# A change to a kernel

A Trainium2 kernel in Tile for eight cores. Each change is traced through the code before it is run; then its result is given, and at the end why.

## The inputs

From the reference program:

~~~python
kernel_name = 'mk_conv_seq_d2_conv_nchw512_r2_c874f6'
~~~

The reference program's inputs, by name, type and shape, before any split over the cores:

~~~text
x: bfloat16 [4, 256, 32, 32]
L0_conv_gn_w: bfloat16 [256]
L0_conv_gn_b: bfloat16 [256]
L0_conv_wq: bfloat16 [256, 256]
L0_conv_bq: bfloat16 [256]
L0_conv_wk: bfloat16 [256, 256]
L0_conv_bk: bfloat16 [256]
L0_conv_wv: bfloat16 [256, 256]
L0_conv_bv: bfloat16 [256]
L0_conv_wo: bfloat16 [256, 256]
L0_conv_bo: bfloat16 [256]
L1_conv_wb: bfloat16 [32, 256]
L1_conv_bb: bfloat16 [32]
L1_conv_wc: bfloat16 [32, 256]
L1_conv_bc: bfloat16 [32]
L1_conv_wd: bfloat16 [256, 256]
L1_conv_bd: bfloat16 [256]
L1_conv_alpha: bfloat16 [1]
L1_conv_beta: bfloat16 [1]
~~~

## The kernel

This version passes the check below.

~~~python
import numpy as np
import ml_dtypes
import concourse.tile as tile
from concourse import bass, mybir
from concourse.libnrt import PhysicalAddress, get_dma_mask_from_physical, logical_to_physical_core_id
BF = mybir.dt.bfloat16
F32 = mybir.dt.float32
AF = mybir.ActivationFunctionType
ALU = mybir.AluOpType
AX = mybir.AxisListType
ET = mybir.EngineType
EPS = 1e-5
def input_shard_spec():
    return {"x": (("core_a", "core_b"), None, None, None)}
def _phys(arm, rank):
    base = arm.logical - arm.logical % 8
    p = logical_to_physical_core_id(base + rank, arm.node_id_4, trn_type="TRN2")
    return PhysicalAddress.from_phys(p, node_id=arm.node_id_4), p
def kernel(tc, ins, outs):
    nc = tc.nc
    PE, ACT, DVE, POOL, SP = nc.tensor, nc.scalar, nc.vector, nc.gpsimd, nc.sync
    cst_np = np.concatenate(
        [np.eye(128), np.kron(np.eye(16), np.ones((8, 8))) / 8.0], axis=1
    ).astype(ml_dtypes.bfloat16)
    cst_d = nc.inline_tensor(cst_np, name="cst_c")
    with (
        tc.sbuf_pool(name="w", bufs=1) as wp,
        tc.sbuf_pool(name="work", bufs=2) as kp,
        tc.psum_pool(name="ps", bufs=2) as pp,
        tc.manual_schedule(engines={ET.PE, ET.Activation, ET.DVE, ET.SP, ET.Pool}),
    ):
        body(tc, nc, ins, outs[0], cst_d, wp, kp, pp, PE, ACT, DVE, POOL, SP)
def body(tc, nc, ins, out, cst_d, wp, kp, pp, PE, ACT, DVE, POOL, SP):
    def W(shape, dt, name):
        return wp.tile(list(shape), dt, name=name)
    def psT(shape=(128, 1024), dt=BF):
        return pp.tile(list(shape), dt, name="T", tag="T")
    def psO(shape=(128, 512), dt=F32):
        return pp.tile(list(shape), dt, name="O", tag="O")
    def psS():
        return pp.tile([128, 1024], F32, name="S", tag="S")
    x_sb = W([128, 2, 1024], BF, "x_sb")
    fcx = [W([128, 4, 128], BF, "fcx0"), W([128, 4, 128], BF, "fcx1")]
    fdx = [W([128, 4, 512], BF, "fdx0"), W([128, 4, 512], BF, "fdx1")]
    x1T = fdx[0][:, :, 256:512]
    x1To = fdx[1][:, :, 256:512]
    gA = W([128, 8, 2, 256], BF, "gA")
    gB = W([128, 8, 256], BF, "gB")
    gC = W([128, 8, 256], BF, "gC")
    cc_cm = tc.collective(
        replica_groups=[list(range(8))],
        shared_outs=[fcx[1][:], fdx[1][:], gA[:], gB[:], gC[:]],
        sems=19,
    )
    cc = cc_cm.__enter__()
    warm = W([128, 512], BF, "warm")
    DVE.memset(warm[:], 0.0)
    ACT.preload_act_table_set("natural_log_exp_and_others")
    xv = ins["x"][0].rearrange("(t p) h w -> p t (h w)", p=128)
    for t in range(2):
        for hh in range(2):
            SP.dma_start(out=x_sb[:, t, hh * 512 : hh * 512 + 512], in_=xv[:, t, hh * 512 : hh * 512 + 512])
    def wload(eng, name):
        t = W([128, 2, 256], BF, name)
        eng.dma_start(out=t[:], in_=ins[name][:, :].rearrange("(t p) c -> p t c", p=128))
        return t
    def row(ap):
        return ap.rearrange("(t p) -> t p", t=1)
    wk = wload(SP, "L0_conv_wk")
    wq = wload(SP, "L0_conv_wq")
    cst = W([128, 256], BF, "cst")
    SP.dma_start(out=cst[:], in_=cst_d[:, :])
    eye = cst[:, 0:128]
    va = W([6, 128], BF, "va")
    for i, n in enumerate(["L0_conv_gn_w", "L0_conv_gn_b", "L0_conv_bq"]):
        POOL.dma_start(out=va[2 * i : 2 * i + 2, :], in_=ins[n][:].rearrange("(t p) -> t p", p=128))
    vb = W([5, 128], BF, "vb")
    POOL.dma_start(out=vb[0:1, 0:32], in_=row(ins["L1_conv_bb"][:]))
    for i, n in enumerate(["L0_conv_bv", "L1_conv_bd"]):
        POOL.dma_start(out=vb[2 * i + 1 : 2 * i + 3, :], in_=ins[n][:].rearrange("(t p) -> t p", p=128))
    wo = wload(SP, "L0_conv_wo")
    wv = wload(SP, "L0_conv_wv")
    bo_row = W([1, 256], BF, "bo_row")
    ab = W([1, 2], BF, "ab")
    SP.dma_start(out=bo_row[:], in_=row(ins["L0_conv_bo"][:]))
    SP.dma_start(out=ab[:, 0:1], in_=row(ins["L1_conv_alpha"][:]))
    SP.dma_start(out=ab[:, 1:2], in_=row(ins["L1_conv_beta"][:]))
    wd = wload(SP, "L1_conv_wd")
    wbc = W([64, 256], BF, "wbc")
    SP.dma_start(out=wbc[0:32, :], in_=ins["L1_conv_wb"][:, :])
    SP.dma_start(out=wbc[32:64, :], in_=ins["L1_conv_wc"][:, :])
    halfv = DVE.partition_id() % 2
    halfp = POOL.partition_id() % 2
    ones = W([1, 128], BF, "ones")
    DVE.memset(ones[:], 1.0)
    mone = W([128, 1], F32, "mone")
    POOL.memset(mone[:], -1.0)
    ws = psS()
    for _ in range(8):
        PE.matmul(ws[:, 0:512], lhsT=warm[:, 0:128], rhs=warm[:], start=True, stop=True)
    grp = W([128, 128], F32, "grp")
    st = W([128, 4, 6], F32, "st")
    m0 = W([128, 2], F32, "m0")
    mv = W([128, 2, 2], F32, "mv")
    sa = W([128, 2], F32, "sa")
    junk = W([128, 512], BF, "junk")
    xT = W([128, 8, 256], BF, "xT")
    def sqm(m):
        DVE.scalar_tensor_tensor(out=m[:, 1:2], in0=m[:, 0:1], scalar=m[:, 0:1], in1=m[:, 1:2], op0=ALU.mult, op1=ALU.add)
    DVE.bn_stats(out=st[:, 0, :], in_=x_sb[:, 0, 0:512])
    ACT.activation(out=junk[:], in_=x_sb[:, 0, 512:1024], func=AF.Copy, scale=1.0 / 1024, accum_out=sa[:, 0:1])
    ACT.activation(out=junk[:], in_=x_sb[:, 0, 512:1024], func=AF.Square, scale=1.0 / 32, accum_out=sa[:, 1:2])
    DVE.bn_stats(out=st[:, 2, :], in_=x_sb[:, 1, 0:512])
    DVE.bn_aggr(out=m0[:], in_=st[:, 0, :])
    DVE.bn_stats(out=st[:, 3, :], in_=x_sb[:, 1, 512:1024])
    sqm(m0[:])
    DVE.bn_aggr(out=mv[:, 1, :], in_=st[:, 2:4, :].rearrange("p a b -> p (a b)"))
    DVE.scalar_tensor_tensor(out=mv[:, 0, :], in0=m0[:], scalar=0.5, in1=sa[:], op0=ALU.mult, op1=ALU.add)
    sqm(mv[:, 1, :])
    ACT.copy(out=grp[:], in_=cst[:, 128:256])
    MT = W([128, 2, 256], BF, "MT")
    MTs = [W([128, 256], BF, "MTs0"), W([128, 256], BF, "MTs1")]
    mps = psS()[:].rearrange("p (a b) -> p a b", a=2)
    for t in range(2):
        for o in range(2):
            PE.matmul(mps[:, t, 0:256], lhsT=wq[:, o, t * 128 : t * 128 + 128], rhs=wk[:, o, :], start=o == 0, stop=o == 1)
    ACT.mul(out=MT[:], in_=mps[:, :, 0:256], mul=1.0 / 16.0)
    gps = psO((128, 8))
    g4 = gps[:, 0:4].rearrange("p (a b) -> p a b", b=2)
    PE.matmul(gps[:, 0:4], lhsT=grp[:], rhs=mv[:].rearrange("p a b -> p (a b)"), start=True, stop=True)
    vps = psT((128, 16))
    PE.transpose(vps[:, 0:6], va[:], eye[0:6, 0:6])
    xtp = [psT(), None]
    def xtr(t):
        for b in range(8):
            PE.transpose(xtp[t][:, b * 128 : b * 128 + 128], x_sb[:, t, b * 128 : b * 128 + 128], eye)
    xtr(0)
    def wtr(w, tp):
        for o in range(2):
            for t in range(2):
                PE.transpose(tp[:, t, o * 128 : o * 128 + 128], w[:, o, t * 128 : t * 128 + 128], eye)
    wop = psO((128, 2, 256), BF)
    wtr(wo, wop)
    gm = W([128, 2], F32, "gm")
    var = W([128, 2], F32, "var")
    nm2 = W([128, 2], F32, "nm2")
    lv = W([128, 2], F32, "lv")
    rstd = W([128, 2], F32, "rstd")
    vc = W([128, 6], F32, "vc")
    vd = W([128, 5], F32, "vd")
    gw16 = W([128, 2], F32, "gw16")
    bq16 = W([128, 2], BF, "bq16")
    gbb = W([128, 2], BF, "gbb")
    DVE.tensor_copy(out=gm[:], in_=g4[:, :, 0])
    DVE.tensor_scalar(out=gw16[:], in0=vps[:, 0:2], scalar1=1.0 / 16, scalar2=None, op0=ALU.mult)
    DVE.scalar_tensor_tensor(out=nm2[:], in0=gm[:], scalar=-1.0, in1=gm[:], op0=ALU.mult, op1=ALU.mult)
    DVE.tensor_scalar(out=bq16[:], in0=vps[:, 4:6], scalar1=1.0 / 16, scalar2=None, op0=ALU.mult)
    DVE.scalar_tensor_tensor(out=var[:], in0=g4[:, :, 1], scalar=EPS, in1=nm2[:], op0=ALU.add, op1=ALU.add)
    DVE.tensor_copy(out=gbb[:], in_=vps[:, 2:4])
    DVE.tensor_copy(out=vc[:], in_=vps[:, 0:6])
    im = ACT.mul(out=MTs[0][:], in_=mps[:, 0, 0:256], mul=gw16[:, 0:1])
    ACT.activation(out=lv[:], in_=var[:], func=AF.Ln)
    ACT.activation(out=rstd[:], in_=lv[:], func=AF.Exp, scale=-0.5)
    im2 = DVE.tensor_scalar(out=MTs[1][:], in0=mps[:, 1, 0:256], scalar1=gw16[:, 1:2], scalar2=None, op0=ALU.mult)
    tc.declare_no_dep(im2.ins, im.ins, reason="separate PSUM banks")
    for t in range(2):
        cs = slice(t * 128, t * 128 + 128)
        for o in range(2):
            PE.matmul(gps[:, 4 + t : 5 + t], lhsT=wk[:, o, cs], rhs=bq16[:, o : o + 1], start=o == 0, stop=False)
        for o in range(2):
            PE.matmul(gps[:, 4 + t : 5 + t], lhsT=MT[:, o, cs], rhs=gbb[:, o : o + 1], start=False, stop=o == 1)
    POOL.tensor_copy(out=vb[0:1, 32:128].rearrange("p (a b) -> p a b", b=32), in_=vb[0:1, 0:32].rearrange("p (a b) -> p a b", a=1).to_broadcast([1, 3, 32]))
    PE.transpose(vps[:, 6:11], vb[:], eye[0:5, 0:5])
    uw = W([128, 2], F32, "uw")
    DVE.tensor_copy(out=uw[:], in_=gps[:, 4:6])
    DVE.tensor_copy(out=vd[:], in_=vps[:, 6:11])
    xtp[1] = psT()
    xtr(1)
    woT = W([128, 2, 256], BF, "woT")
    ACT.copy(out=woT[:], in_=wop[:])
    z = W([128, 2, 512], BF, "z")
    def mkz(b):
        for t in range(2):
            DVE.tensor_scalar(
                out=z[:, t, b * 256 : b * 256 + 256], in0=x_sb[:, t, bass.ds(halfv * 512 + b * 256, 256)],
                scalar1=gm[:, t : t + 1], scalar2=rstd[:, t : t + 1], op0=ALU.subtract, op1=ALU.mult,
            )
    mkz(0)
    s = W([128, 2], F32, "s")
    us = W([128, 2], F32, "us")
    DVE.tensor_tensor(out=s[:], in0=rstd[:], in1=vc[:, 0:2], op=ALU.mult)
    DVE.tensor_tensor(out=us[:], in0=uw[:], in1=s[:], op=ALU.mult)
    u = [W([128, 512], BF, "u0"), W([128, 512], BF, "u1")]
    def mku(b):
        qs = slice(b * 256, b * 256 + 256)
        ups = [psO((128, 256)), psO((128, 256))]
        for k in range(2):
            for t in range(2):
                PE.matmul(ups[t][:], lhsT=MTs[k][:, t * 128 : t * 128 + 128], rhs=z[:, k, qs], start=k == 0, stop=k == 1)
        ACT.activation(out=u[0][:, qs], in_=ups[0][:], func=AF.Identity, scale=s[:, 0:1], bias=us[:, 0:1])
        DVE.tensor_scalar(out=u[1][:, qs], in0=ups[1][:], scalar1=uw[:, 1:2], scalar2=s[:, 1:2], op0=ALU.add, op1=ALU.mult)
    mku(0)
    mkz(1)
    M2 = W([128, 2, 256], BF, "M2")
    M2s = W([128, 2, 256], BF, "M2s")
    ps = psS()[:, 0:512].rearrange("p (a b) -> p a b", a=2)
    for t in range(2):
        for m in range(2):
            PE.matmul(ps[:, t, :], lhsT=wv[:, m, t * 128 : t * 128 + 128], rhs=woT[:, m, :], start=m == 0, stop=m == 1)
    ACT.copy(out=M2[:], in_=ps)
    for t in range(2):
        ACT.mul(out=M2s[:, t, :], in_=ps[:, t, :], mul=s[:, t : t + 1])
    tb = W([128, 2], F32, "tb")
    tbc = W([128, 4, 128], BF, "tbc")
    POOL.tensor_tensor(out=tb[:], in0=gm[:], in1=s[:], op=ALU.mult)
    POOL.tensor_tensor(out=tb[:], in0=vc[:, 2:4], in1=tb[:], op=ALU.subtract)
    for t in range(2):
        POOL.tensor_copy(out=tbc[:, t, :], in_=tb[:, t : t + 1].to_broadcast([128, 128]))
    for t in range(2):
        POOL.tensor_copy(out=tbc[:, 2 + t, :], in_=vd[:, 1 + t : 2 + t].to_broadcast([128, 128]))
    S = [None] * 4
    nm = [None] * 4
    P = [None] * 4
    l = [None] * 4
    r = [None] * 4
    pt = [None] * 4
    y0 = [None] * 4
    nh = [None] * 4
    fps = [None] * 4
    def sS(i, split=False):
        S[i] = psS()
        q = slice(i * 128, i * 128 + 128)
        if split:
            nh[i] = kp.tile([128, 2], F32, name="nh")
        for hh in range(2):
            ks = slice(hh * 512, hh * 512 + 512)
            for t in range(2):
                im = PE.matmul(S[i][:, ks], lhsT=u[t][:, q], rhs=x_sb[:, t, ks], start=t == 0, stop=t == 1)
                if split and hh:
                    tc.declare_no_dep(im.ins, ir.ins, reason="separate PSUM banks")
            if split:
                ir = DVE.tensor_reduce(out=nh[i][:, hh : hh + 1], in_=S[i][:, ks], axis=AX.X, op=ALU.max, negate=True)
        if split:
            mnh(i)
    def mx(i):
        nm[i] = kp.tile([128, 1], F32, name="nm", bufs=4)
        DVE.tensor_reduce(out=nm[i][:], in_=S[i][:], axis=AX.X, op=ALU.max, negate=True)
    def mnh(i):
        nm[i] = kp.tile([128, 1], F32, name="nm", bufs=4)
        DVE.tensor_tensor(out=nm[i][:], in0=nh[i][:, 0:1], in1=nh[i][:, 1:2], op=ALU.min)
    def mxe(i, e):
        if e == 0:
            nh[i] = kp.tile([128, 2], F32, name="nh")
        im = DVE.tensor_reduce(
            out=nh[i][:, e : e + 1], in_=S[i][:, e * 512 : e * 512 + 512], axis=AX.X, op=ALU.max, negate=True
        )
        if e == 1:
            mnh(i)
        return im
    def ex(i):
        P[i] = kp.tile([128, 1024], BF, name="P")
        l[i] = kp.tile([128, 1], F32, name="l", bufs=4)
        ACT.activation(out=P[i][:], in_=S[i][:], func=AF.Exp, bias=nm[i][:, 0:1], accum_out=l[i][:])
    def rc(i, eng=None):
        r[i] = kp.tile([128, 1], F32, name="r", bufs=4)
        if eng is POOL:
            POOL.tensor_tensor(out=r[i][:], in0=l[i][:], in1=mone[:], op=ALU.pow)
        else:
            DVE.reciprocal(out=r[i][:], in_=l[i][:])
    def sT(i, mode="D"):
        if mode in ("S", "AA"):
            tps = [psT((128, 512)), psT((128, 512))]
        else:
            tp = psT()
            tps = [tp[:, 0:512], tp[:, 512:1024]]
        for j in range(8):
            PE.transpose(tps[j // 4][:, (j % 4) * 128 : (j % 4) * 128 + 128], P[i][:, j * 128 : j * 128 + 128], eye)
        if mode in ("S", "AA"):
            pts = [kp.tile([128, 512], BF, name="pa"), kp.tile([128, 512], BF, name="pb")]
            (DVE.tensor_copy if mode == "S" else ACT.copy)(out=pts[0][:], in_=tps[0][:])
            ACT.copy(out=pts[1][:], in_=tps[1][:])
        else:
            p2 = kp.tile([128, 1024], BF, name="pt")
            (DVE.tensor_copy if mode == "D" else ACT.copy)(out=p2[:], in_=tp[:])
            pts = [p2[:, 0:512], p2[:, 512:1024]]
        pt[i] = [pts[j // 4][:, (j % 4) * 128 : (j % 4) * 128 + 128] for j in range(8)]
    def sPV(i, mid=None):
        o = psO((128, 2, 128))
        for ct in range(2):
            if ct and mid:
                mid()
            for j in range(8):
                PE.matmul(o[:, ct, :], lhsT=xT[:, j, ct * 128 : ct * 128 + 128], rhs=pt[i][j], start=j == 0, stop=j == 7)
        y0[i] = kp.tile([128, 2, 128], BF, name="y0")
        ACT.copy(out=y0[i][:], in_=o[:])
    def sX(i):
        o = psO((128, 256))
        for ct in range(2):
            PE.matmul(o[:], lhsT=y0[i][:, ct, :], rhs=M2s[:, ct, :], start=ct == 0, stop=ct == 1)
        DVE.scalar_tensor_tensor(out=x1T[:, i, :], in0=o[:], scalar=r[i][:, 0:1], in1=xres[:, i, :], op0=ALU.mult, op1=ALU.add)
    x1 = W([128, 2, 512], BF, "x1")
    fb = W([128, 512], BF, "fb")
    def sTr(i):
        tp = psT((128, 2, 128))
        for t in range(2):
            PE.transpose(tp[:, t, :], x1T[:, i, t * 128 : t * 128 + 128], eye)
        (DVE.tensor_copy if i % 2 else ACT.copy)(out=x1[:, :, i * 128 : i * 128 + 128], in_=tp[:])
    def sF(i):
        q = slice(i * 128, i * 128 + 128)
        if i < 2:
            o = psS()
            fps[i] = [o[:, 0:128], o[:, 128:256], o[:, 512:768]]
        else:
            o = psO() if i == 2 else psT((128, 512), F32)
            fps[i] = [o[:, 0:128], o[:, 128:256], o[:, 256:512]]
        for k in range(2):
            for t in range(2):
                PE.matmul(fps[i][k], lhsT=wbT[:, t, 1 - k], rhs=x1[:, t, q], start=t == 0, stop=t == 1)
        for t in range(2):
            PE.matmul(fps[i][2], lhsT=x1[:, t, q], rhs=wdT[:, t, :], start=t == 0, stop=t == 1)
    def evc(i):
        ACT.copy(out=fcx[0][:, i, :], in_=fps[i][0])
    def evd(i):
        ACT.copy(out=fdx[0][:, i, 0:256], in_=fps[i][2])
    def evb(i):
        ACT.activation(out=fb[:, i * 128 : i * 128 + 128], in_=fps[i][1], func=AF.Identity, bias=vd[:, 0:1])
    sS(0, True)
    ACT.copy(out=xT[:, :, 0:128], in_=xtp[0][:].rearrange("p (a b) -> p a b", b=128))
    mku(1)
    DVE.tensor_copy(out=xT[:, :, 128:256], in_=xtp[1][:].rearrange("p (a b) -> p a b", b=128))
    sS(1)
    ex(0)
    mx(1)
    c2p = psO((128, 260))
    PE.matmul(c2p[:, 256:258], lhsT=ones[:], rhs=ab[:], start=True, stop=True)
    PE.matmul(c2p[:, 0:256], lhsT=ones[:], rhs=bo_row[:], start=True, stop=False)
    for m in range(2):
        PE.matmul(c2p[:, 0:256], lhsT=tbc[:, 2 + m, :], rhs=woT[:, m, :], start=False, stop=False)
    for m in range(2):
        PE.matmul(c2p[:, 0:256], lhsT=tbc[:, m, :], rhs=M2[:, m, :], start=False, stop=m == 1)
    c2c = W([128, 260], F32, "c2c")
    abv = c2c[:, 256:258]
    ACT.copy(out=c2c[:, 0:258], in_=c2p[:, 0:258])
    abd = W([128, 2], F32, "abd")
    POOL.tensor_scalar(out=abd[:], in0=vd[:, 3:5], scalar1=abv[:, 0:1], scalar2=None, op0=ALU.mult)
    xres = W([128, 4, 256], F32, "xres")
    for i in range(4):
        POOL.tensor_tensor(out=xres[:, i, :], in0=xT[:, bass.ds(halfp * 4 + i, 1), :].rearrange("p a b -> p (a b)"), in1=c2c[:, 0:256], op=ALU.add)
    wdT = W([128, 2, 256], BF, "wdT")
    wdp = psO((128, 2, 256), BF)
    wtr(wd, wdp)
    rc(0)
    DVE.tensor_scalar(out=wdT[:], in0=wdp[:], scalar1=abv[:, 0:1], scalar2=None, op0=ALU.mult)
    sT(0)
    ex(1)
    sS(2)
    mx(2)
    rc(1)
    wbT = W([128, 2, 2, 128], BF, "wbT")
    tp = psO((128, 2, 64), BF)
    for t in range(2):
        PE.transpose(tp[:, t, :], wbc[:, t * 128 : t * 128 + 128], eye[0:64, 0:64])
    for t in range(2):
        DVE.tensor_copy(
            out=wbT[:, t].rearrange("p a (r k) -> p a r k", r=4),
            in_=tp[:, t, :].rearrange("p (a r k) -> p a r k", a=2, r=1).to_broadcast([128, 2, 4, 32]),
        )
    sT(1)
    sS(3)
    ex(2)
    mx(3)
    rc(2)
    sPV(0)
    sT(2)
    sX(0)
    ex(3)
    rc(3)
    sPV(1)
    sTr(0)
    sT(3)
    sX(1)
    sPV(2)
    sPV(3, lambda: sX(2))
    sTr(1)
    sF(0)
    evc(0)
    evd(0)
    sX(3)
    sTr(2)
    sF(1)
    evc(1)
    evd(1)
    evb(0)
    evb(1)
    sTr(3)
    sF(2)
    evc(2)
    sF(3)
    evc(3)
    evd(2)
    evd(3)
    evb(2)
    evb(3)
    A = psO((128, 2, 256))
    def attn(src, i, first=False, last=False):
        for ct in range(2):
            PE.matmul(A[:, ct, :], lhsT=src[:, i, ct * 128 : ct * 128 + 128], rhs=src[:, i, :], start=first and ct == 0, stop=last and ct == 1)
    S[0], S[1] = psS(), psS()
    nodep = []
    def s1(i, c0, c1, hh, k0, k1, g):
        q = slice(i * 128, i * 128 + 128)
        rows = slice(32 * g, 32 * g + 32)
        return PE.matmul(S[i][:, c0 * 128 : c1 * 128], lhsT=fb[rows, q], rhs=fcx[hh][rows, k0:k1, :], start=True, stop=True, tile_position=(32 * g, 0))
    def s1e(e):
        for hh in range(2):
            for i in range(2):
                im = s1(i, 4 * e + 2 * hh, 4 * e + 2 * hh + 2, hh, 2 * e, 2 * e + 2, 2 * e + i)
                if e:
                    tc.declare_no_dep(im.ins, nodep[i].ins, reason="separate PSUM banks")
    kmap = {i: [(0, 0), (0, 1), (1, 0), (1, 1), (0, 2), (0, 3), (1, 2), (1, 3)] for i in range(2)}
    kmap.update({i: [(0, 0), (0, 1), (0, 2), (0, 3), (1, 0), (1, 1), (1, 2), (1, 3)] for i in range(2, 4)})
    for arm in tc.SwitchCoreId([ET.Pool], n=256):
        rank = arm.logical % 8
        pa, p = _phys(arm, rank ^ 1)
        mask = get_dma_mask_from_physical(arm.pa.phys, p)
        for k, i in ((0, 0), (1, 0), (0, 1), (1, 1), (0, 2), (0, 3), (1, 2), (1, 3)):
            ex_t = (fcx, fdx)[k]
            cc.remote_dma(ex_t[1][:, i, :], ex_t[0][:, i, :], remote_sem=cc.sems[4 * k + i], pid=pa.pnc, routing_id=pa.rid, dma_engine_mask=mask)
    for i in range(4):
        cc.wait_inc(cc.sems[i], 16, acquire=[fcx[1][:, i, :]])
    for i in range(4):
        cc.wait_inc(cc.sems[4 + i], 16, acquire=[fdx[1][:, i, :]])
    s1e(0)
    for i in range(4):
        attn(x1T, i, first=i == 0)
    nodep.append(mxe(0, 0))
    nodep.append(mxe(1, 0))
    s1e(1)
    for i in range(4):
        attn(x1To, i, last=i == 3)
    x2 = W([128, 2, 512], F32, "x2")
    def mkx2(g):
        for t in range(2):
            POOL.tensor_scalar(
                out=x2[:, t, g * 256 : g * 256 + 256], in0=x1[:, t, g * 256 : g * 256 + 256],
                scalar1=2.0, scalar2=abd[:, t : t + 1], op0=ALU.mult, op1=ALU.add,
            )
    def evG(dst, G, ot, g):
        DVE.scalar_tensor_tensor(out=dst, in0=G, scalar=1.0, in1=x2[:, ot, g * 256 : g * 256 + 256], op0=ALU.mult, op1=ALU.add)
    mkx2(0)
    def pn(i):
        Pn = kp.tile([128, 1024], BF, name="Pn")
        rc(i)
        DVE.tensor_scalar(out=Pn[:], in0=P[i][:], scalar1=r[i][:, 0:1], scalar2=None, op0=ALU.mult)
        P[i] = Pn
    def pv1(G, i, ot, first, last):
        for j in range(8):
            hh, k = kmap[i][j]
            PE.matmul(
                G[:, (i % 2) * 128 : (i % 2) * 128 + 128], lhsT=fdx[hh][:, k, ot * 128 : ot * 128 + 128],
                rhs=pt[i][j], start=first and j == 0, stop=last and j == 7,
            )
    def attx(G, g, ot, start, stop):
        gs = slice(g * 256, g * 256 + 256)
        for dt in range(2):
            PE.matmul(G, lhsT=attT[:, dt, ot * 128 : ot * 128 + 128], rhs=x1[:, dt, gs], start=start and dt == 0, stop=stop and dt == 1)
    mxe(0, 1)
    ex(0)
    mxe(1, 1)
    ex(1)
    mn = W([128, 2], F32, "mn")
    DVE.tensor_reduce(out=mn[:], in_=A[:], axis=AX.X, op=ALU.min)
    G = psO((128, 2, 256))
    def dummy(n):
        for _ in range(n):
            PE.matmul(G[:].rearrange("p a b -> p (a b)"), lhsT=warm[:, 0:128], rhs=warm[:], start=True, stop=True)
    dummy(2)
    pn(0)
    S[2], S[3] = psS(), psS()
    for h in range(2):
        s1(2, 4 * h, 4 * h + 4, h, 0, 4, h)
    mx(2)
    E = W([128, 2, 256], BF, "E")
    la = W([128, 2], F32, "la")
    def mkE(ct):
        ACT.activation(out=E[:, ct, :], in_=A[:, ct, :], func=AF.Exp, bias=mn[:, ct : ct + 1], scale=-1.0, accum_out=la[:, ct : ct + 1])
    dummy(1)
    mkE(0)
    sT(0, "S")
    mkE(1)
    for h in range(2):
        s1(3, 4 * h, 4 * h + 4, h, 0, 4, 2 + h)
    dummy(2)
    pn(1)
    ra = W([128, 2], F32, "ra")
    DVE.reciprocal(out=ra[:], in_=la[:])
    ex(2)
    mx(3)
    En = W([128, 2, 256], BF, "En")
    for ct in range(2):
        POOL.tensor_scalar(out=En[:, ct, :], in0=E[:, ct, :], scalar1=ra[:, ct : ct + 1], scalar2=abv[:, 1:2], op0=ALU.mult, op1=ALU.mult)
    mkx2(1)
    pv1(G[:, 0], 0, 0, True, False)
    sT(1, "S")
    ex(3)
    pv1(G[:, 1], 0, 1, False, False)
    tp = psT((128, 2, 256))
    for ct in range(2):
        for t in range(2):
            PE.transpose(tp[:, t, ct * 128 : ct * 128 + 128], En[:, ct, t * 128 : t * 128 + 128], eye)
    attT = W([128, 2, 256], BF, "attT")
    DVE.tensor_copy(out=attT[:], in_=tp[:])
    pn(2)
    pv1(G[:, 0], 1, 0, False, False)
    pv1(G[:, 1], 1, 1, False, False)
    attx(G[:, 0], 0, 0, False, False)
    attx(G[:, 1], 0, 1, False, True)
    sT(2, "AA")
    pn(3)
    for ot in range(2):
        evG(gA[:, 0, ot], G[:, ot], ot, 0)
    sT(3, "S")
    G1 = [psS()[:, 0:256], psS()[:, 0:256]]
    for ot in range(2):
        attx(G1[ot], 1, ot, True, False)
        pv1(G1[ot], 2, ot, False, False)
        pv1(G1[ot], 3, ot, False, True)
        evG((gB, gC)[ot][:, 0], G1[ot], ot, 1)
    ov = out[:, :, :, :].rearrange("b (t p) (f g h) w -> p t b f g (h w)", p=128, f=2, g=2)
    for arm in tc.SwitchCoreId([ET.Pool, ET.SP], n=256):
        rank = arm.logical % 8
        if rank:
            pa, p = _phys(arm, 0)
            mask = get_dma_mask_from_physical(arm.pa.phys, p)
            for k, gt in enumerate([gA, gB, gC]):
                sem = cc.sems[7 + rank if k == 0 else 13 + 2 * k + rank // 4]
                cc.remote_dma(gt[:, rank], gt[:, 0], remote_sem=sem, pid=pa.pnc, routing_id=pa.rid, dma_engine_mask=mask)
        else:
            def inc(ranks):
                return sum(bin(get_dma_mask_from_physical(_phys(arm, rr)[1], arm.pa.phys)).count("1") for rr in ranks)
            for rr in (0, 1, 3, 5, 4, 7, 2, 6):
                if rr:
                    cc.wait_inc(cc.sems[7 + rr], inc([rr]), acquire=[gA[:, rr]])
                SP.dma_start(out=ov[:, :, rr // 2, rr % 2, 0], in_=gA[:, rr])
            for k, gt in ((1, gB), (2, gC)):
                for far in range(2):
                    rs = slice(far * 4, far * 4 + 4)
                    bs = slice(far * 2, far * 2 + 2)
                    cc.wait_inc(cc.sems[13 + 2 * k + far], inc(range(max(1, far * 4), far * 4 + 4)), acquire=[gt[:, rs]])
                    for f in range(2):
                        SP.dma_start(out=ov[:, k - 1, bs, f, 1], in_=gt[:, rs].rearrange("p (b f) n -> p f b n", f=2)[:, f])
    cc_cm.__exit__(None, None, None)
~~~

## The check

Each version is built for the chip and then run in the instruction-level simulator with its race detector on. The run must end, and the outputs must be finite and agree with the reference within bounds. A version can fail by a data race, a semaphore race, a deadlock, NaN or inf, wrong values, a read of memory that it has not written, or a refusal by the build. The simulator fills memory that was never written with NaN and refuses most reads of bytes that still belong to an earlier tile. Tile gives a tile its slot at its first write; tiles of one tag take their slots in the order in which the code first writes them, while other ready work may be reordered; a deadlock over slots is found when the kernel is built. The race detector takes semaphore waits and drains, with what follows from them, as order. Queue order serves between TensorE's matmuls and transposes, except in the row-tile case below; on another engine it does not order a compute instruction's write after an earlier compute instruction's read, whatever the distance. It also counts as data races, when nothing orders them, two engines on one PSUM bank and 32-partition quadrant, reads included; two matmuls from different row tiles of one tiling mode into one bank and quadrant; and two Pool instructions in which different Q7 cores both read or both write the same 16 partitions, the cores being counted from each operand's start partition. A wait on an engine's compute instruction covers its earlier compute instructions. Most reads of SBUF or PSUM bytes last written under another tensor's name are refused, padding included.

## Change 1, to the kernel above

~~~diff
--- before.py
+++ after.py
@@ -41,16 +41,15 @@
         return pp.tile([128, 1024], F32, name="S", tag="S")
     x_sb = W([128, 2, 1024], BF, "x_sb")
     fcx = [W([128, 4, 128], BF, "fcx0"), W([128, 4, 128], BF, "fcx1")]
-    fdx = [W([128, 4, 512], BF, "fdx0"), W([128, 4, 512], BF, "fdx1")]
-    x1T = fdx[0][:, :, 256:512]
-    x1To = fdx[1][:, :, 256:512]
+    fdx = [W([128, 4, 514], BF, "fdx0"), W([128, 4, 514], BF, "fdx1")]
+    x1T = fdx[0][:, :, 258:514]
+    x1To = fdx[1][:, :, 258:514]
     gA = W([128, 8, 2, 256], BF, "gA")
-    gB = W([128, 8, 256], BF, "gB")
-    gC = W([128, 8, 256], BF, "gC")
+    gB = W([128, 8, 2, 256], BF, "gB")
     cc_cm = tc.collective(
         replica_groups=[list(range(8))],
-        shared_outs=[fcx[1][:], fdx[1][:], gA[:], gB[:], gC[:]],
-        sems=19,
+        shared_outs=[fcx[1][:], fdx[1][:], gA[:], gB[:]],
+        sems=17,
     )
     cc = cc_cm.__enter__()
     warm = W([128, 512], BF, "warm")
@@ -75,6 +74,7 @@
     for i, n in enumerate(["L0_conv_gn_w", "L0_conv_gn_b", "L0_conv_bq"]):
         POOL.dma_start(out=va[2 * i : 2 * i + 2, :], in_=ins[n][:].rearrange("(t p) -> t p", p=128))
     vb = W([5, 128], BF, "vb")
+    POOL.memset(vb[:], 0.0)
     POOL.dma_start(out=vb[0:1, 0:32], in_=row(ins["L1_conv_bb"][:]))
     for i, n in enumerate(["L0_conv_bv", "L1_conv_bd"]):
         POOL.dma_start(out=vb[2 * i + 1 : 2 * i + 3, :], in_=ins[n][:].rearrange("(t p) -> t p", p=128))
@@ -93,8 +93,14 @@
     halfp = POOL.partition_id() % 2
     ones = W([1, 128], BF, "ones")
     DVE.memset(ones[:], 1.0)
-    mone = W([128, 1], F32, "mone")
-    POOL.memset(mone[:], -1.0)
+    ind = W([1, 128], BF, "ind")
+    POOL.memset(ind[:], 0.0)
+    POOL.memset(ind[:].rearrange("p (a b) -> p a b", b=64)[:, :, 32:33], 1.0)
+    POOL.memset(fdx[0][:, :, 256:258], 1.0)
+    wbT = W([128, 2, 2, 128], BF, "wbT")
+    POOL.memset(wbT[:], 0.0)
+    nmx = W([128, 4, 128], BF, "nmx")
+    POOL.memset(nmx[:], 0.0)
     ws = psS()
     for _ in range(8):
         PE.matmul(ws[:, 0:512], lhsT=warm[:, 0:128], rhs=warm[:], start=True, stop=True)
@@ -169,7 +175,7 @@
             PE.matmul(gps[:, 4 + t : 5 + t], lhsT=wk[:, o, cs], rhs=bq16[:, o : o + 1], start=o == 0, stop=False)
         for o in range(2):
             PE.matmul(gps[:, 4 + t : 5 + t], lhsT=MT[:, o, cs], rhs=gbb[:, o : o + 1], start=False, stop=o == 1)
-    POOL.tensor_copy(out=vb[0:1, 32:128].rearrange("p (a b) -> p a b", b=32), in_=vb[0:1, 0:32].rearrange("p (a b) -> p a b", a=1).to_broadcast([1, 3, 32]))
+    POOL.tensor_copy(out=vb[0:1, 64:96], in_=vb[0:1, 0:32])
     PE.transpose(vps[:, 6:11], vb[:], eye[0:5, 0:5])
     uw = W([128, 2], F32, "uw")
     DVE.tensor_copy(out=uw[:], in_=gps[:, 4:6])
@@ -248,42 +254,20 @@
     def mnh(i):
         nm[i] = kp.tile([128, 1], F32, name="nm", bufs=4)
         DVE.tensor_tensor(out=nm[i][:], in0=nh[i][:, 0:1], in1=nh[i][:, 1:2], op=ALU.min)
-    def mxe(i, e):
-        if e == 0:
-            nh[i] = kp.tile([128, 2], F32, name="nh")
-        im = DVE.tensor_reduce(
-            out=nh[i][:, e : e + 1], in_=S[i][:, e * 512 : e * 512 + 512], axis=AX.X, op=ALU.max, negate=True
-        )
-        if e == 1:
-            mnh(i)
-        return im
     def ex(i):
         P[i] = kp.tile([128, 1024], BF, name="P")
         l[i] = kp.tile([128, 1], F32, name="l", bufs=4)
         ACT.activation(out=P[i][:], in_=S[i][:], func=AF.Exp, bias=nm[i][:, 0:1], accum_out=l[i][:])
-    def rc(i, eng=None):
+    def rc(i):
         r[i] = kp.tile([128, 1], F32, name="r", bufs=4)
-        if eng is POOL:
-            POOL.tensor_tensor(out=r[i][:], in0=l[i][:], in1=mone[:], op=ALU.pow)
-        else:
-            DVE.reciprocal(out=r[i][:], in_=l[i][:])
-    def sT(i, mode="D"):
-        if mode in ("S", "AA"):
-            tps = [psT((128, 512)), psT((128, 512))]
-        else:
-            tp = psT()
-            tps = [tp[:, 0:512], tp[:, 512:1024]]
+        DVE.reciprocal(out=r[i][:], in_=l[i][:])
+    def sT(i):
+        tp = psT()
         for j in range(8):
-            PE.transpose(tps[j // 4][:, (j % 4) * 128 : (j % 4) * 128 + 128], P[i][:, j * 128 : j * 128 + 128], eye)
-        if mode in ("S", "AA"):
-            pts = [kp.tile([128, 512], BF, name="pa"), kp.tile([128, 512], BF, name="pb")]
-            (DVE.tensor_copy if mode == "S" else ACT.copy)(out=pts[0][:], in_=tps[0][:])
-            ACT.copy(out=pts[1][:], in_=tps[1][:])
-        else:
-            p2 = kp.tile([128, 1024], BF, name="pt")
-            (DVE.tensor_copy if mode == "D" else ACT.copy)(out=p2[:], in_=tp[:])
-            pts = [p2[:, 0:512], p2[:, 512:1024]]
-        pt[i] = [pts[j // 4][:, (j % 4) * 128 : (j % 4) * 128 + 128] for j in range(8)]
+            PE.transpose(tp[:, j * 128 : j * 128 + 128], P[i][:, j * 128 : j * 128 + 128], eye)
+        p2 = kp.tile([128, 1024], BF, name="pt")
+        DVE.tensor_copy(out=p2[:], in_=tp[:])
+        pt[i] = [p2[:, j * 128 : j * 128 + 128] for j in range(8)]
     def sPV(i, mid=None):
         o = psO((128, 2, 128))
         for ct in range(2):
@@ -315,7 +299,9 @@
             fps[i] = [o[:, 0:128], o[:, 128:256], o[:, 256:512]]
         for k in range(2):
             for t in range(2):
-                PE.matmul(fps[i][k], lhsT=wbT[:, t, 1 - k], rhs=x1[:, t, q], start=t == 0, stop=t == 1)
+                PE.matmul(fps[i][k], lhsT=wbT[:, t, 1 - k], rhs=x1[:, t, q], start=t == 0, stop=t == 1 and k == 1)
+            if k == 0:
+                PE.matmul(fps[i][0], lhsT=ind[:], rhs=ones[:], start=False, stop=True)
         for t in range(2):
             PE.matmul(fps[i][2], lhsT=x1[:, t, q], rhs=wdT[:, t, :], start=t == 0, stop=t == 1)
     def evc(i):
@@ -356,14 +342,13 @@
     sS(2)
     mx(2)
     rc(1)
-    wbT = W([128, 2, 2, 128], BF, "wbT")
     tp = psO((128, 2, 64), BF)
     for t in range(2):
         PE.transpose(tp[:, t, :], wbc[:, t * 128 : t * 128 + 128], eye[0:64, 0:64])
     for t in range(2):
         DVE.tensor_copy(
-            out=wbT[:, t].rearrange("p a (r k) -> p a r k", r=4),
-            in_=tp[:, t, :].rearrange("p (a r k) -> p a r k", a=2, r=1).to_broadcast([128, 2, 4, 32]),
+            out=wbT[:, t].rearrange("p a (r k) -> p a r k", r=2)[:, :, :, 0:32],
+            in_=tp[:, t, :].rearrange("p (a r k) -> p a r k", a=2, r=1).to_broadcast([128, 2, 2, 32]),
         )
     sT(1)
     sS(3)
@@ -407,146 +392,195 @@
             PE.matmul(A[:, ct, :], lhsT=src[:, i, ct * 128 : ct * 128 + 128], rhs=src[:, i, :], start=first and ct == 0, stop=last and ct == 1)
     S[0], S[1] = psS(), psS()
     nodep = []
-    def s1(i, c0, c1, hh, k0, k1, g):
+    mt = [None]
+    def s1(dst, i, hh, k0, k1, g):
         q = slice(i * 128, i * 128 + 128)
-        rows = slice(32 * g, 32 * g + 32)
-        return PE.matmul(S[i][:, c0 * 128 : c1 * 128], lhsT=fb[rows, q], rhs=fcx[hh][rows, k0:k1, :], start=True, stop=True, tile_position=(32 * g, 0))
+        rows = slice(64 * g, 64 * g + 64)
+        return PE.matmul(dst, lhsT=fb[rows, q], rhs=fcx[hh][rows, k0:k1, :], start=True, stop=True, tile_position=(64 * g, 0))
     def s1e(e):
         for hh in range(2):
             for i in range(2):
-                im = s1(i, 4 * e + 2 * hh, 4 * e + 2 * hh + 2, hh, 2 * e, 2 * e + 2, 2 * e + i)
+                c0 = 4 * e + 2 * hh
+                im = s1(S[i][:, c0 * 128 : c0 * 128 + 256], i, hh, 2 * e, 2 * e + 2, i)
                 if e:
                     tc.declare_no_dep(im.ins, nodep[i].ins, reason="separate PSUM banks")
-    kmap = {i: [(0, 0), (0, 1), (1, 0), (1, 1), (0, 2), (0, 3), (1, 2), (1, 3)] for i in range(2)}
-    kmap.update({i: [(0, 0), (0, 1), (0, 2), (0, 3), (1, 0), (1, 1), (1, 2), (1, 3)] for i in range(2, 4)})
+    def mxh(i, e, src):
+        if e == 0:
+            nh[i] = kp.tile([128, 2], F32, name="nh")
+        im = DVE.tensor_reduce(out=nh[i][:, e : e + 1], in_=src, axis=AX.X, op=ALU.max, negate=True)
+        if e:
+            a, b = [nh[i][:, k : k + 1].rearrange("p (a b) -> p a b", b=1).to_broadcast([128, 2, 1]) for k in range(2)]
+            DVE.tensor_tensor(out=nmx[:, i].rearrange("p (a b) -> p a b", b=64)[:, :, 32:33], in0=a, in1=b, op=ALU.min)
+        return im
+    def mtr(i):
+        PE.transpose(mt[0][:, i, :], nmx[:, i, :], eye)
+    def fbrow(i, cp):
+        for row in (32, 96):
+            cp(out=fb[row : row + 1, i * 128 : i * 128 + 128], in_=mt[0][row : row + 1, i, :])
+    def st(i):
+        q = slice(i * 128, i * 128 + 128)
+        for k in range(4):
+            for hh in range(2):
+                rows = slice(64 * hh, 64 * hh + 64)
+                c = (4 * hh + k) * 128
+                PE.matmul(S[i][:, c : c + 128], lhsT=fcx[hh][rows, k, :], rhs=fb[rows, q], start=True, stop=True, tile_position=(64 * hh, 0))
+    def expt(i, n):
+        pt[i] = kp.tile([128, 1024], BF, name="pq")
+        w = 1024 // n
+        for h in range(n):
+            ACT.activation(out=pt[i][:, h * w : h * w + w], in_=S[i][:, h * w : h * w + w], func=AF.Exp)
+    G = [None] * 4
+    def pv(i, j0=0, j1=8):
+        if j0 == 0:
+            G[i] = psT((128, 512), F32)
+        for j in range(j0, j1):
+            PE.matmul(G[i][:, 0:257], lhsT=pt[i][:, j * 128 : j * 128 + 128], rhs=fdx[j // 4][:, j % 4, 0:257], start=j == 0, stop=j == 7)
     for arm in tc.SwitchCoreId([ET.Pool], n=256):
         rank = arm.logical % 8
         pa, p = _phys(arm, rank ^ 1)
         mask = get_dma_mask_from_physical(arm.pa.phys, p)
-        for k, i in ((0, 0), (1, 0), (0, 1), (1, 1), (0, 2), (0, 3), (1, 2), (1, 3)):
+        for k, i in ((0, 0), (0, 1), (1, 0), (1, 1), (0, 2), (0, 3), (1, 2), (1, 3)):
             ex_t = (fcx, fdx)[k]
-            cc.remote_dma(ex_t[1][:, i, :], ex_t[0][:, i, :], remote_sem=cc.sems[4 * k + i], pid=pa.pnc, routing_id=pa.rid, dma_engine_mask=mask)
-    for i in range(4):
-        cc.wait_inc(cc.sems[i], 16, acquire=[fcx[1][:, i, :]])
-    for i in range(4):
-        cc.wait_inc(cc.sems[4 + i], 16, acquire=[fdx[1][:, i, :]])
+            cc.remote_dma(ex_t[1][:, i, :], ex_t[0][:, i, :], remote_sem=cc.sems[2 if k else i // 2], pid=pa.pnc, routing_id=pa.rid, dma_engine_mask=mask)
+    for i in range(2):
+        cc.wait_inc(cc.sems[i], 32, acquire=[fcx[1][:, 2 * i : 2 * i + 2, :]])
+    cc.wait_inc(cc.sems[2], 64, acquire=[fdx[1][:]])
     s1e(0)
     for i in range(4):
         attn(x1T, i, first=i == 0)
-    nodep.append(mxe(0, 0))
-    nodep.append(mxe(1, 0))
+    for i in range(2):
+        nodep.append(mxh(i, 0, S[i][:, 0:512]))
     s1e(1)
+    S2 = [psT((128, 512), F32), psT((128, 512), F32)]
+    for h in range(2):
+        s1(S2[h][:], 2, h, 0, 4, h)
     for i in range(4):
         attn(x1To, i, last=i == 3)
     x2 = W([128, 2, 512], F32, "x2")
-    def mkx2(g):
+    for g in range(2):
         for t in range(2):
             POOL.tensor_scalar(
                 out=x2[:, t, g * 256 : g * 256 + 256], in0=x1[:, t, g * 256 : g * 256 + 256],
                 scalar1=2.0, scalar2=abd[:, t : t + 1], op0=ALU.mult, op1=ALU.add,
             )
-    def evG(dst, G, ot, g):
-        DVE.scalar_tensor_tensor(out=dst, in0=G, scalar=1.0, in1=x2[:, ot, g * 256 : g * 256 + 256], op0=ALU.mult, op1=ALU.add)
-    mkx2(0)
-    def pn(i):
-        Pn = kp.tile([128, 1024], BF, name="Pn")
-        rc(i)
-        DVE.tensor_scalar(out=Pn[:], in0=P[i][:], scalar1=r[i][:, 0:1], scalar2=None, op0=ALU.mult)
-        P[i] = Pn
-    def pv1(G, i, ot, first, last):
-        for j in range(8):
-            hh, k = kmap[i][j]
-            PE.matmul(
-                G[:, (i % 2) * 128 : (i % 2) * 128 + 128], lhsT=fdx[hh][:, k, ot * 128 : ot * 128 + 128],
-                rhs=pt[i][j], start=first and j == 0, stop=last and j == 7,
-            )
-    def attx(G, g, ot, start, stop):
-        gs = slice(g * 256, g * 256 + 256)
-        for dt in range(2):
-            PE.matmul(G, lhsT=attT[:, dt, ot * 128 : ot * 128 + 128], rhs=x1[:, dt, gs], start=start and dt == 0, stop=stop and dt == 1)
-    mxe(0, 1)
-    ex(0)
-    mxe(1, 1)
-    ex(1)
+    E = W([128, 2, 256], BF, "E")
+    En = W([128, 2, 256], BF, "En")
+    la = W([128, 2], F32, "la")
+    ra = W([128, 2], F32, "ra")
     mn = W([128, 2], F32, "mn")
-    DVE.tensor_reduce(out=mn[:], in_=A[:], axis=AX.X, op=ALU.min)
-    G = psO((128, 2, 256))
-    def dummy(n):
-        for _ in range(n):
-            PE.matmul(G[:].rearrange("p a b -> p (a b)"), lhsT=warm[:, 0:128], rhs=warm[:], start=True, stop=True)
-    dummy(2)
-    pn(0)
-    S[2], S[3] = psS(), psS()
-    for h in range(2):
-        s1(2, 4 * h, 4 * h + 4, h, 0, 4, h)
-    mx(2)
-    E = W([128, 2, 256], BF, "E")
-    la = W([128, 2], F32, "la")
+    attT = W([128, 2, 256], BF, "attT")
     def mkE(ct):
         ACT.activation(out=E[:, ct, :], in_=A[:, ct, :], func=AF.Exp, bias=mn[:, ct : ct + 1], scale=-1.0, accum_out=la[:, ct : ct + 1])
-    dummy(1)
+    def mkEn(ct):
+        DVE.reciprocal(out=ra[:, ct : ct + 1], in_=la[:, ct : ct + 1])
+        POOL.tensor_scalar(out=En[:, ct, :], in0=E[:, ct, :], scalar1=ra[:, ct : ct + 1], scalar2=abv[:, 1:2], op0=ALU.mult, op1=ALU.mult)
+    y = [None] * 4
+    oT = [None] * 4
+    def attx(i):
+        oT[i] = psO((128, 2, 128))[:] if i < 2 else psS()[:, 0:256].rearrange("p (a b) -> p a b", a=2)
+        for t in range(2):
+            for dt in range(2):
+                PE.matmul(
+                    oT[i][:, t, :], lhsT=attT[:, dt, t * 128 : t * 128 + 128],
+                    rhs=x1[:, dt, i * 128 : i * 128 + 128], start=t == 0 and dt == 0, stop=False,
+                )
+    def mky(i, split=False):
+        r[i] = kp.tile([128, 1], F32, name="r", bufs=4)
+        y[i] = kp.tile([128, 256], BF, name="y")
+        DVE.reciprocal(out=r[i][:], in_=G[i][:, 256:257])
+        if split:
+            im = ACT.mul(out=y[i][:, 128:256], in_=G[i][:, 128:256], mul=r[i][:, 0:1])
+        n = 128 if split else 256
+        im2 = DVE.tensor_scalar(out=y[i][:, 0:n], in0=G[i][:, 0:n], scalar1=r[i][:, 0:1], scalar2=None, op0=ALU.mult)
+        if split:
+            tc.declare_no_dep(im2.ins, im.ins, reason="both only read")
+    def otr(i):
+        for t in range(2):
+            PE.matmul(oT[i][:, t, :], lhsT=y[i][:, t * 128 : t * 128 + 128], rhs=eye, start=False, stop=t == 1)
+    def evo(i):
+        h = slice((i % 2) * 128, (i % 2) * 128 + 128)
+        DVE.scalar_tensor_tensor(
+            out=(gA, gB)[i // 2][:, 0, :, h], in0=oT[i], scalar=1.0,
+            in1=x2[:, :, i * 128 : i * 128 + 128], op0=ALU.mult, op1=ALU.add,
+        )
+    mxh(0, 1, S[0][:, 512:1024])
+    mt[0] = psO((128, 4, 128), BF)
+    mtr(0)
+    fbrow(0, ACT.copy)
+    mxh(1, 1, S[1][:, 512:1024])
+    S[0] = psS()
+    S[1] = psS()
+    st(0)
+    expt(0, 2)
+    DVE.tensor_reduce(out=mn[:], in_=A[:], axis=AX.X, op=ALU.min)
+    mtr(1)
+    fbrow(1, DVE.tensor_copy)
+    for _ in range(3):
+        PE.matmul(S[1][:, 0:512], lhsT=warm[:, 0:128], rhs=warm[:], start=True, stop=True)
+    st(1)
     mkE(0)
-    sT(0, "S")
     mkE(1)
+    mxh(2, 0, S2[0][:])
+    mxh(2, 1, S2[1][:])
+    S[3] = psS()
     for h in range(2):
-        s1(3, 4 * h, 4 * h + 4, h, 0, 4, 2 + h)
-    dummy(2)
-    pn(1)
-    ra = W([128, 2], F32, "ra")
-    DVE.reciprocal(out=ra[:], in_=la[:])
-    ex(2)
-    mx(3)
-    En = W([128, 2, 256], BF, "En")
+        s1(S[3][:, h * 512 : h * 512 + 512], 3, h, 0, 4, h)
+    expt(1, 1)
+    pv(0)
+    mtr(2)
+    mkEn(0)
+    mxh(3, 0, S[3][:, 0:512])
+    mkEn(1)
+    fbrow(2, DVE.tensor_copy)
+    mxh(3, 1, S[3][:, 512:1024])
+    tp = psO((128, 2, 256), BF)
     for ct in range(2):
-        POOL.tensor_scalar(out=En[:, ct, :], in0=E[:, ct, :], scalar1=ra[:, ct : ct + 1], scalar2=abv[:, 1:2], op0=ALU.mult, op1=ALU.mult)
-    mkx2(1)
-    pv1(G[:, 0], 0, 0, True, False)
-    sT(1, "S")
-    ex(3)
-    pv1(G[:, 1], 0, 1, False, False)
-    tp = psT((128, 2, 256))
-    for ct in range(2):
         for t in range(2):
             PE.transpose(tp[:, t, ct * 128 : ct * 128 + 128], En[:, ct, t * 128 : t * 128 + 128], eye)
-    attT = W([128, 2, 256], BF, "attT")
-    DVE.tensor_copy(out=attT[:], in_=tp[:])
-    pn(2)
-    pv1(G[:, 0], 1, 0, False, False)
-    pv1(G[:, 1], 1, 1, False, False)
-    attx(G[:, 0], 0, 0, False, False)
-    attx(G[:, 1], 0, 1, False, True)
-    sT(2, "AA")
-    pn(3)
-    for ot in range(2):
-        evG(gA[:, 0, ot], G[:, ot], ot, 0)
-    sT(3, "S")
-    G1 = [psS()[:, 0:256], psS()[:, 0:256]]
-    for ot in range(2):
-        attx(G1[ot], 1, ot, True, False)
-        pv1(G1[ot], 2, ot, False, False)
-        pv1(G1[ot], 3, ot, False, True)
-        evG((gB, gC)[ot][:, 0], G1[ot], ot, 1)
+    mtr(3)
+    S[2] = psS()
+    st(2)
+    ACT.copy(out=attT[:], in_=tp[:])
+    expt(2, 1)
+    fbrow(3, DVE.tensor_copy)
+    pv(1, 0, 3)
+    mky(0)
+    S[3] = psS()
+    st(3)
+    pv(1, 3, 8)
+    expt(3, 2)
+    attx(0)
+    otr(0)
+    evo(0)
+    mky(1)
+    attx(1)
+    otr(1)
+    evo(1)
+    pv(2)
+    attx(2)
+    mky(2)
+    pv(3)
+    otr(2)
+    evo(2)
+    attx(3)
+    mky(3, True)
+    otr(3)
+    evo(3)
     ov = out[:, :, :, :].rearrange("b (t p) (f g h) w -> p t b f g (h w)", p=128, f=2, g=2)
-    for arm in tc.SwitchCoreId([ET.Pool, ET.SP], n=256):
+    for arm in tc.SwitchCoreId([ET.Pool, ET.SP, ET.Activation], n=256):
         rank = arm.logical % 8
         if rank:
             pa, p = _phys(arm, 0)
             mask = get_dma_mask_from_physical(arm.pa.phys, p)
-            for k, gt in enumerate([gA, gB, gC]):
-                sem = cc.sems[7 + rank if k == 0 else 13 + 2 * k + rank // 4]
-                cc.remote_dma(gt[:, rank], gt[:, 0], remote_sem=sem, pid=pa.pnc, routing_id=pa.rid, dma_engine_mask=mask)
+            for k, gt in enumerate([gA, gB]):
+                cc.remote_dma(gt[:, rank], gt[:, 0], remote_sem=cc.sems[2 + 7 * k + rank], pid=pa.pnc, routing_id=pa.rid, dma_engine_mask=mask)
         else:
-            def inc(ranks):
-                return sum(bin(get_dma_mask_from_physical(_phys(arm, rr)[1], arm.pa.phys)).count("1") for rr in ranks)
-            for rr in (0, 1, 3, 5, 4, 7, 2, 6):
-                if rr:
-                    cc.wait_inc(cc.sems[7 + rr], inc([rr]), acquire=[gA[:, rr]])
-                SP.dma_start(out=ov[:, :, rr // 2, rr % 2, 0], in_=gA[:, rr])
-            for k, gt in ((1, gB), (2, gC)):
-                for far in range(2):
-                    rs = slice(far * 4, far * 4 + 4)
-                    bs = slice(far * 2, far * 2 + 2)
-                    cc.wait_inc(cc.sems[13 + 2 * k + far], inc(range(max(1, far * 4), far * 4 + 4)), acquire=[gt[:, rs]])
-                    for f in range(2):
-                        SP.dma_start(out=ov[:, k - 1, bs, f, 1], in_=gt[:, rs].rearrange("p (b f) n -> p f b n", f=2)[:, f])
+            n = 0
+            for k, gt in enumerate([gA, gB]):
+                for rr in (0, 1, 2, 4, 5, 6, 3, 7):
+                    if rr:
+                        inc = bin(get_dma_mask_from_physical(_phys(arm, rr)[1], arm.pa.phys)).count("1")
+                        cc.wait_inc(cc.sems[2 + 7 * k + rr], inc, acquire=[gt[:, rr]])
+                    (SP, ACT)[n % 2].dma_start(out=ov[:, :, rr // 2, rr % 2, k], in_=gt[:, rr])
+                    n += 1
     cc_cm.__exit__(None, None, None)
~~~

### Trace

1. The hunks in order.
- `fdx` rows grow from 512 to 514 columns and `x1T`/`x1To` move to 258:514. `gB`/`gC` merge into `gB`, and `sems` goes 19 → 17.
- `vb` gets a Pool memset. `ind`, `wbT`, `nmx` and `fdx[0][:, :, 256:258]` get Pool memsets, and `mone` goes.
- The `vb` copy now fills 64:96 only.
- `mxe`, the modes of `sT` and the Pool branch of `rc` go.
- `sF` adds a K=1 matmul of `ind` and `ones`; the `wbT` copies fill 32 of each 64 columns.
- The second layer is rewritten: `s1` on 64-row tiles, `mxh`, `mtr`, `fbrow`, `st`, `expt`, `pv`, `attx`, `mky`, `otr`, `evo`, over tags T, O, S, `pq`, `y`, `nh`.
- Exchange semaphores become 0–2, gather semaphores 3–16. The output DMAs alternate SP and ACT.

2. Does every new operand have a writer? `vb` row 0 is zeroed, then DMA-filled at 0:32 and copied to 64:96; rows 1–4 come whole from DMA. `wbT` is zeroed before DVE fills columns 0–31 and 64–95 of each half. So `fps[i][1]` rows 32–63 and 96–127 are 0, with bias 0 from `vd[:, 0:1]`; `fb` rows 32 and 96 start at 0. `ind` is 1 at columns 32 and 96, so `lhsT=ind[:], rhs=ones[:]` puts 1 in those rows of `fcx`. `nmx` is zeroed whole before `mtr` reads it. The ones columns 256:258 travel inside `fdx[0][:, i, :]` to the partner. All reads are covered.

3. Do the `sF` flags hold? Slice 0 takes t=0 with start, t=1, then `start=False, stop=True` for `ind`. Slice 1 starts only afterwards. By the Trainium skill's PSUM page that start clears bits, not data, and slice 0 is finished, so its sum stays.

4. Semaphores. Exchange: DMAs i=0,1 of `fcx` add 2·16 to sem 0, i=2,3 add 32 to sem 1, and four `fdx` DMAs add 64 to sem 2. The waits are 32, 32 and 64, full totals. Gather: `2 + 7 * k + rank` gives 3..9 for k=0 and 10..16 for k=1, so index 16 is the last of 17. Each gather semaphore has one sender and one wait. No collision.

5. Do row tiles collide in a bank? `s1e` uses row tile 64·i for `S[i]` only, in bank 0 for e=0 and bank 1 for e=1. `S2[h]` and `S[3]` half h use row tile 64·h, each in its own bank. In `st`, `c = (4 * hh + k) * 128` puts hh=0 at 0–511 (bank 0) and hh=1 at 512–1023 (bank 1). The three warm matmuls write bank 0 of `S[1]` with the whole array, another tiling mode, before `st(1)`; only row tile 0 follows there. Within each tile, no two row tiles of one mode meet in a bank.

6. Slots of S (two of two banks). The order is old S0, old S1, new S0, new S1, raw S3, S2, S3, oT2, oT3. New S0 needs `mxh(0, 1)`, new S1 needs `mxh(1, 1)`, raw S3 needs `expt(0, 2)`, and S2 needs `expt(1, 1)`. The last S3 needs `mxh(3, 1)`, oT2 needs `expt(2, 1)` and oT3 needs `expt(3, 2)`. Each releasing instruction stands earlier in the code than the write that waits for it.

7. Slots of T and O. T: `S2[0]`, `S2[1]`, `G[0]`..`G[3]`. `pv(0)` waits for `mxh(2, 0)`, `pv(1)` for `mxh(2, 1)`, `pv(2)` for `mky(0)`, `pv(3)` for `mky(1)`; all stand earlier. O: `A`, `mt`, `tp`, oT0, oT1. `tp` needs `mkE(1)`, and the oT tiles need `fbrow(3)` and the `attT` copy. `pq`: `pt[2]` needs `pv(0)`, `pt[3]` needs `pv(1, 3, 8)`, both earlier. `nh`: `mxh(2, 0)` needs `mxh(0, 1)`. No cycle appears.

8. Are the values right? `st` contracts rows 0–31 plus row 32 (1 times the negated maximum), giving transposed scores less the maximum. The maximum is rounded to bf16, but numerator and denominator share it, and column 256 of `G[i]` sums the same `pt`. `mky` divides, `otr` multiplies by `eye` for y transposed, and `attx` has started the bank once. Its t=1 half finds cleared bits and overwrites, then `otr` adds. `evo` shapes are [128,2,128] on each operand. `def st` rebinds the name of the statistics tile, whose uses all come earlier.

9. `declare_no_dep` in `s1e(1)`: the matmul writes columns 512:1024 of `S[i]`, while `nodep[i]` is the reduce over 0:512. `S[i]` spans two banks of 512 fp32, so the parts lie in separate banks. Harmless.

10. `declare_no_dep` in `mky(3, True)` is another use. Its lines are `im = ACT.mul(out=y[i][:, 128:256], in_=G[i][:, 128:256], ...)` and `im2 = DVE.tensor_scalar(out=y[i][:, 0:n], in0=G[i][:, 0:n], ...)`, then `tc.declare_no_dep(im2.ins, im.ins, reason="both only read")`. `G[3]` is `psT((128, 512), F32)`: 2048 bytes, exactly one bank. ScalarE reads columns 128–255 and VectorE reads columns 0–127 of that one bank, over all four quadrants. Does reading alone excuse it? The PSUM page of the Trainium skill says that ScalarE-read with VectorE-read on one bank and quadrant raises the collision, at disjoint columns too. The check likewise counts reads.

11. Could another edge order the pair? Both need `r[3]` from the DVE reciprocal; that puts each after the reciprocal and says nothing between the two. The `y[3]` slot waits for `otr(1)`, a TensorE read of `y[1]`. The outputs are disjoint columns of `y[3]`. ACT's preceding instruction is a half of `expt(3, 2)`, which `pv(3)` already consumed. `otr(3)` waits for both, but later. Between the DVE reciprocal and the DVE `tensor_scalar` there is no wait on the ACT multiply, and the ACT multiply waits for no DVE work after the reciprocal. The only ordering edge was the one removed, so the pair is unordered on every schedule.

12. Remaining places. `fbrow` copies one row from partition 32 or 96 of `mt` to the same partition of `fb`, starts that fall on quadrant boundaries. Later `mtr` writes to the bank of `mt` keep their Tile edges against `fbrow` reads. The output DMAs read `gt[:, rr]` after the matching wait, and rr=0 is local. Nothing there fails earlier.

13. Weighing: builds, slots, semaphores and values close in steps 2–9. The one fault is step 10, certain because step 11 finds no order. The forecast is a data race: the ACT and DVE reads of the `G[3]` bank in `mky(3, True)`.

Verdict before the run: it fails with a data race (chance of passing: 5 in 100).

### Result

The version failed with a data race.

~~~text
concourse.bass_interp.WorkerRaceCondition: Worker process crashed during simulation: 1 (exit code 1), 2 (exit code 1), 3 (exit code 1), 4 (exit code 1), 5 (exit code 1), 6 (exit code 1), 7 (exit code 1), 8 (exit code 1)
Worker 1 raised bass_rust.PsumBankConflict: PSUM bank conflict (core 0): DVE READ(T_2836) and the earlier Activation READ(T_2836) both use PSUM bank 7, partitions 0-31, and nothing orders them: the earlier instruction is Activation instruction #49 and engine DVE is only synchronized with Activation instructions through #48. Two engines may not access one 2048-byte PSUM bank within the same 32-partition quadrant at the same time, reads included and whether or not their bytes overlap (here partitions 0-127 on Activation and 0-127 on DVE): the bank is one single-ported RAM per partition and the h [cut]
Prior Instruction I-2856 : ACT Activation wait:S[DVE_88]>=83 out=[dt.bfloat16@y_2854_set+128:[[256, 128], [1, 128]]] in=[dt.float32@T_2836_set+128:[[512, 128], [1, 128]], 0, dt.float32@r_2853_set:[[1, 128], [1, 1]], 0] func=ActivationFunctionType.Identity  update:S[Activation_88]++1 layer=timed_kernel
Current Instruction I-2857 : DVE TensorScalarPtr wait:S[DVE_88]>=83 out=[dt.bfloat16@y_2854_set:[[256, 128], [1, 128]]] in=[dt.float32@T_2836_set:[[512, 128], [1, 128]], dt.float32@r_2853_set:[[1, 128], [1, 1]]] op0=AluOpType.mult reverse0=False op1=AluOpType.bypass reverse1=False apply_transpose=False is_tensor_scalar_addr=False is_scalar_tensor_tensor=False is_tensor_tensor_scan=False negate_second_output=False  update:S[DVE_88]++1 layer=timed_kernel
Prior Instruction Traceback:
File "kernel.py", line 32, in kernel
bo
~~~

## Trying a fix

Steps 10 and 11 found this fault. Prior instruction I-2856 is the ACT multiply of `mky(3, True)` and I-2857 its DVE `tensor_scalar`. `T_2836` is `G[3]` in bank 7, and DVE, synchronized only through Activation #48, lacks the edge to #49 that `declare_no_dep` removed.

~~~diff
--- before.py
+++ after.py
@@ -492,7 +492,5 @@
             im = ACT.mul(out=y[i][:, 128:256], in_=G[i][:, 128:256], mul=r[i][:, 0:1])
         n = 128 if split else 256
-        im2 = DVE.tensor_scalar(out=y[i][:, 0:n], in0=G[i][:, 0:n], scalar1=r[i][:, 0:1], scalar2=None, op0=ALU.mult)
-        if split:
-            tc.declare_no_dep(im2.ins, im.ins, reason="both only read")
+        DVE.tensor_scalar(out=y[i][:, 0:n], in0=G[i][:, 0:n], scalar1=r[i][:, 0:1], scalar2=None, op0=ALU.mult)
     def otr(i):
         for t in range(2):
~~~

Without the declaration Tile keeps its same-bank edge, so the DVE read of `G[3]` waits for the ACT read. The wait adds no cycle: the ACT multiply needs only the DVE reciprocal before it. No tile, slot or semaphore total changes. The other `declare_no_dep` calls name separate banks. The remaining risk is a fault in `otr(3)`, `evo(3)`, the gather or the values, which the crash kept from running; the trace closes those. Chance of passing: 89 in 100.

The patched version passed the check.

The run confirms the cure: the ACT and DVE reads of `G[3]` are now ordered, and the simulator passes all that follows; the patched version was not run on a chip. The split of `mky(3, True)` stays, without the overlap of its halves. The forecast's "needs only the DVE reciprocal before it" leaves out `pv(3)` and the `y` slot that `otr(1)` frees. Its conclusion holds, as both stand earlier.

## Why change 1 failed

The deciding rule is stated in the message and on the Trainium skill's PSUM page: two engines may not use one bank and quadrant at once, reads included, whatever the columns. Before the change VectorE alone evacuated `G`, in `evG`, so no such pair existed. On a chip the fault does harm if the reads overlap: that page measured a ScalarE read against a VectorE read raising `PSUM_COLLISION` and returning wrong data.

The trace in hindsight. The forecast was right. Steps 10 and 11 decided it, and both hold. Step 9's contrast holds by arithmetic: `S[i]` is 1024 fp32, 4096 bytes, two banks, so that declaration joins different banks. That the patched version keeps everything else and passes settles, for the simulator, the semaphore, slot, row-tile and value doubts closed in steps 2 to 8 and the remaining places in step 12.

To carry over. When a change splits one PSUM evacuation between ScalarE and VectorE and declares the two independent, check that the halves lie in different banks or quadrants, or that something else orders them; that both only read does not excuse them.
